# A change to a kernel

A Trainium2 kernel in raw Bass. Each change is traced through the code before it is run; then its result is given, and at the end why.

## The inputs

From the reference program:

~~~python
kernel_name = 'mk_metaformer_d1_conv_nchw256_r4_f57372'
_drawn_inputs = setup_inputs
def setup_inputs(seed: int=0):
    np.random.seed(seed)
    _w = jnp.asarray
    def _rec_inputs():
        import jax
        import jax.numpy as jnp
        _gk = jax.random.key(seed)
        x = -7.109e-05 + 0.9999 * jax.random.normal(jax.random.fold_in(_gk, 1), (16, 64, 32, 32), jnp.float32)
        return x
    x = _rec_inputs()
    def _L0_conv_setup():
        import jax, jax.numpy as jnp
        import numpy as np
        B, C, H, W_ = (16, 64, 32, 32)
        key = jax.random.key(seed)
        k1, k2 = jax.random.split(key)
        x = jax.random.normal(k1, (B, C, H, W_), dtype=jnp.float32)
        Wm = jax.random.normal(k2, (C, C), dtype=jnp.float32) * (1.0 / np.sqrt(C))
        b = jnp.zeros((C,), dtype=jnp.float32)
        return {'x': x, 'W': Wm, 'b': b}
    _L0_conv_all = _L0_conv_setup()
    _L0_conv_in = {k: v for k, v in _L0_conv_all.items() if k in ('W', 'b')}
    del _L0_conv_all
    def _L0_ffn_setup():
        import math
        import jax, jax.numpy as jnp
        import numpy as np
        CAPACITY_FACTOR = 1.25
        key = jax.random.key(seed)
        ks = jax.random.split(key, 5)
        B, L, D, F, E = (8, 2048, 64, 256, 8)
        h = jax.random.normal(ks[0], (B, L, D), dtype=jnp.float32)
        gate_w = jax.random.normal(ks[1], (D, E), dtype=jnp.float32) * 0.02
        gate_b = jnp.zeros((E,), dtype=jnp.float32)
        w1 = jax.random.normal(ks[2], (E, D, F), dtype=jnp.float32) * (1.0 / math.sqrt(D))
        b1 = jnp.zeros((E, F), dtype=jnp.float32)
        w2 = jax.random.normal(ks[3], (E, F, D), dtype=jnp.float32) * (1.0 / math.sqrt(F))
        b2 = jnp.zeros((E, D), dtype=jnp.float32)
        return {'h': h, 'gate_w': gate_w, 'gate_b': gate_b, 'w1': w1, 'b1': b1, 'w2': w2, 'b2': b2}
    _L0_ffn_all = _L0_ffn_setup()
    _L0_ffn_in = {k: v for k, v in _L0_ffn_all.items() if k in ('gate_w', 'gate_b', 'w1', 'b1', 'w2', 'b2')}
    del _L0_ffn_all
    return {'x': x, 'L0_conv_W': _L0_conv_in['W'], 'L0_conv_b': _L0_conv_in['b'], 'L0_ffn_gate_w': _L0_ffn_in['gate_w'], 'L0_ffn_gate_b': _L0_ffn_in['gate_b'], 'L0_ffn_w1': _L0_ffn_in['w1'], 'L0_ffn_b1': _L0_ffn_in['b1'], 'L0_ffn_w2': _L0_ffn_in['w2'], 'L0_ffn_b2': _L0_ffn_in['b2']}
def setup_inputs(seed=0):
    import zlib
    import numpy as np
    out = dict(_drawn_inputs(seed))
    spreads = {'L0_conv_b': (0.0, 0.529),
     'L0_ffn_gate_b': (0.0, 0.1),
     'L0_ffn_b1': (0.0, 0.8),
     'L0_ffn_b2': (0.0, 0.8)}
    factors = {}
    for name, (base, spread) in spreads.items():
        noise = np.random.default_rng([zlib.crc32(name.encode()), seed]).standard_normal(out[name].shape)
        drawn = base * np.exp(spread * noise) if base else spread * noise
        out[name] = jnp.asarray(drawn.astype(out[name].dtype))
    for name, factor in factors.items():
        out[name] = (out[name] * factor).astype(out[name].dtype)
    return out
~~~

## The kernel

This version passes the check below. Parts that the changes do not touch are left out, as marked.

~~~python
import concourse.bass as bass
from concourse import mybir
from contextlib import ExitStack
NB, C, HW = 16, 64, 1024
P = 128
NG = NB // 2
TT = HW // P
S = 2 * TT
E, F = 8, 256
NTOK = NB * HW
CAP = -(-NTOK * 5 // (4 * E))
SLOTS = E * CAP
ROW = C + 2
ST = CAP // P
UT = 4
NU = ST // UT
YB = 5
WP = 3 * F
SIDE = 32
RSQRT_SEED = float(0x5F3759DF)
class Group:
    def __init__(self, loop, offset):
        self.g = 2 * loop + offset
        self.u = offset % 2
        self.half = loop + offset // 2
class Turn:
    def __init__(self, loop, offset, front=True, back=True, ahead=True):
        self.i = 2 * loop + offset
        self.front = Group(loop, offset) if front else None
        self.back = Group(loop, offset - 1) if back else None
        self.ahead = Group(loop, offset + 1) if ahead else None
def unit_at(k, local):
    k, local = k + local // (2 * NU), local % (2 * NU)
    return k, local, 2 * NU * k + local, 2 * k + local // NU, local // NU, local % NU, local % 2
def build(nc, x, conv_w, conv_b, gate_w, gate_b, w1, b1, w2, b2, const, dft, out):
    fp32, bf16, u32, i32 = mybir.dt.float32, mybir.dt.bfloat16, mybir.dt.uint32, mybir.dt.int32
    ALU, ACT, AX = mybir.AluOpType, mybir.ActivationFunctionType, mybir.AxisListType
    slot_rows = nc.dram_tensor("slot_rows", (SLOTS, ROW), fp32, kind="Internal").ap()
    token_out = nc.dram_tensor("token_out", (NTOK, C), fp32, kind="Internal").ap()
    w_parts = nc.dram_tensor("w_parts", (E, P, WP), bf16, kind="Internal").ap()
    b_parts = nc.dram_tensor("b_parts", (3, E, C), bf16, kind="Internal").ap()
    x_rows = x.rearrange("b c h w -> (b c) (h w)")
    out_rows = out.rearrange("b c h w -> (b c) (h w)")
    with ExitStack() as ctx:
        def sb(name, shape, dt=fp32):
            return ctx.enter_context(nc.sbuf_tensor(name, shape, dt))
        def ps(name, shape):
            return ctx.enter_context(nc.psum_tensor(name, shape, fp32))
        def sem(name):
            return ctx.enter_context(nc.semaphore(name))
# ... lines 51 to 56 left out
        ident, centre, before, ones, dft_rows, own_q, scan_keep, e_less_8, token_of = views
# ... lines 58 to 77 left out
        ones3 = sb("ones3", [3, P], bf16)
        ident_b = sb("ident_b", [P, P], bf16)
        empty_row = sb("empty_row", [P, ST, ROW])
        zero_row = sb("zero_row", [P, S, C])
# ... lines 82 to 85 left out
        x1 = sb("x1", [P, S, C])
        x1_all = sb("x1_all", [P, NG, HW])
        x1T = sb("x1T", [P, HW])
        sq2 = sb("sq2", [P, S, C])
# ... lines 90 to 101 left out
        cf_exp = sb("cf_exp", [C, 2])
        cf_den = sb("cf_den", [C, 2])
        cf_col = sb("cf_col", [C, 2])
        sf_all = sb("sf_all", [P, 2, 4, TT])
        sf = sb("sf", [P, S])
        lg = sb("lg", [P, 2, E, TT])
        lgb = sb("lgb", [P, 2, E, TT])
        top = sb("top", [P, S])
        below = sb("below", [P, 2, E, TT])
        cand = sb("cand", [P, 2, E, TT])
        expo = sb("expo", [P, 2, E, TT])
        den = sb("den", [P, S])
        pick = sb("pick", [P, S])
        hot = sb("hot", [P, 2, E, TT])
        run = sb("run", [P, 2, E, TT])
        carry = sb("carry", [P, E])
        start = sb("start", [P, 2, E])
        place = sb("place", [P, 2, E, TT])
        own = sb("own", [P, 2, E, TT])
        rank = sb("rank", [P, S])
        slot_f = sb("slot_f", [P, S])
        over = sb("over", [P, S])
        token_f = sb("token_f", [P, S])
        rows = [sb(f"rows{i}", [P, S, ROW]) for i in range(2)]
        slots = [sb(f"slots{i}", [P, S], u32) for i in range(2)]
        slot_in = [sb(f"slot_in{i}", [P, ST, ROW]) for i in range(2)]
        x_split = [sb(f"x_split{i}", [P, ST, 3, C], bf16) for i in range(2)]
        x_rest = sb("x_rest", [P, ST, C])
        meta = [sb(f"meta{i}", [P, ST, 2]) for i in range(2)]
        xT = [sb(f"xT{i}", [P, 2, 4 * P], bf16) for i in range(2)]
        hid = [sb(f"hid{i}", [P, 2, 4 * P]) for i in range(2)]
        bad = sb("bad", [P, UT, C])
        neg = sb("neg", [P, UT, C])
        pos = sb("pos", [P, UT, C])
        edge = sb("edge", [P, UT, C])
        edge_free = sb("edge_free", [P, 1])
        pool_zero = sb("pool_zero", [P, 1])
        pool_tick = sb("pool_tick", [P, 1])
        ys = [sb(f"ys{i}", [P, UT, C]) for i in range(YB)]
        y_in = [x_in[i][:].rearrange("p (h t c) -> p h t c", h=2, t=TT) for i in range(2)]
        total = [sq1, xn]
        o_sb = [tile[:].rearrange("p s c -> p (s c)") for tile in (mix, sq2)]
        psX = ps("psX", [P, HW])
        psC = ps("psC", [P, HW])
        psD = ps("psD", [P, HW])
        psT = ps("psT", [P, 512])
        psM = ps("psM", [P, 512])
        psTb = psT[:].bitcast(bf16)
        p_freq = psT[0:4 * S, 0:2 * P]
        p_col = psT[0:C, 256:258]
        p_z = psT[0:C, 258:260]
        p_cf = psT[:, 0:P]
        p_sf = psM[:, 0:C]
        p_log = psM[:, P:2 * P]
        p_base = psD[:, 512:512 + 2 * E]
        p_sum = psD[:, 512 + 2 * E:512 + 3 * E]
        centre_in = sem("centre_in")
        const_in = sem("const_in")
        gw_zero = sem("gw_zero")
        zero_set = sem("zero_set")
        eps_set = sem("eps_set")
        ones_set = sem("ones_set")
        pool_ticked = sem("pool_ticked")
        weights_in = sem("weights_in")
        big_in = sem("big_in")
        setup_mm = sem("setup_mm")
        setup_done = sem("setup_done")
        empty_set = sem("empty_set")
        slot_init = sem("slot_init")
        token_init = sem("token_init")
        x_loaded = [sem(f"x_loaded{i}") for i in range(2)]
        x_centred = sem("x_centred")
        x_turned = sem("x_turned")
        squared1 = sem("squared1")
        squared2 = sem("squared2")
        xn_done = sem("xn_done")
        mean_done = sem("mean_done")
        col_mm = sem("col_mm")
        col_done = sem("col_done")
        freq_mm = sem("freq_mm")
        freq_done = sem("freq_done")
        cf_mm = sem("cf_mm")
        cf_exp_done = sem("cf_exp_done")
        sf_mm = sem("sf_mm")
        sf_read = sem("sf_read")
        cf_col_done = sem("cf_col_done")
        colb_done = sem("colb_done")
        cf_read = sem("cf_read")
        squares_summed = [sem(f"squares_summed{i}") for i in range(2)]
        log_done = [sem(f"log_done{i}") for i in range(2)]
        root_done = [sem(f"root_done{i}") for i in range(2)]
        mean_split = sem("mean_split")
        x1_done = sem("x1_done")
        x1_kept = sem("x1_kept")
        x1_turned = sem("x1_turned")
        x1T_done = sem("x1T_done")
        x1_centred = sem("x1_centred")
        logits_mm = sem("logits_mm")
        logits_read = sem("logits_read")
        below_done = sem("below_done")
        exp_done = sem("exp_done")
        numbered = sem("numbered")
        run_done = sem("run_done")
        base_mm = sem("base_mm")
        base_read = sem("base_read")
        rows_done = sem("rows_done")
        slots_done = sem("slots_done")
        rows_out = [sem(f"rows_out{i}") for i in range(2)]
        dve_step = sem("dve_step")
        first_slots = sem("first_slots")
        slot_loaded = [sem(f"slot_loaded{i}") for i in range(2)]
        w_loaded = [sem(f"w_loaded{i}") for i in range(2)]
        parts_done = sem("parts_done")
        parts_left = sem("parts_left")
        parts_kept = sem("parts_kept")
        x_part1 = sem("x_part1")
        x_left = sem("x_left")
        x_part2 = sem("x_part2")
        x_part3 = sem("x_part3")
        meta_done = sem("meta_done")
        b1_done = sem("b1_done")
        slots_turned = sem("slots_turned")
        xT_done = sem("xT_done")
        hid_mm = sem("hid_mm")
        hid_done = sem("hid_done")
        y_mm = sem("y_mm")
        y_read = sem("y_read")
        y_done = sem("y_done")
        y_out = [sem(f"y_out{i}") for i in range(YB)]
        y_loaded = [sem(f"y_loaded{i}") for i in range(2)]
        total_done = sem("total_done")
        out_turned = sem("out_turned")
        out_copied = sem("out_copied")
        stored = [sem(f"stored{i}") for i in range(2)]
        N_CONST = 2 * 16
        N_WEIGHTS = 6 * 16
        N_BIG = 3 * 16
        N_SETUP = 4
        FIRST_STEPS = 7
        TURN_STEPS = 25
        LAST_STEPS = 18
        SET_STEPS = 4
        A_STEPS = SET_STEPS + FIRST_STEPS + (NG - 1) * TURN_STEPS - 1 + LAST_STEPS
        def wait_past(engine, semaphore, value):
            if not isinstance(value, int) or value > 0:
                engine.wait_ge(semaphore, value)
        def each_turn(engine, body):
            body(Turn(0, 0, back=False))
            body(Turn(0, 1))
            body(Turn(0, 2))
            with engine.Fori(1, NG // 2 - 1) as k:
                for o in range(2):
                    body(Turn(k, 1 + o))
            body(Turn(0, NG - 1, ahead=False))
            body(Turn(0, NG, front=False, ahead=False))
        def each_pair(engine, body):
            body(0, False)
            with engine.Fori(1, E // 2 - 1) as k:
                body(k, False)
            body(E // 2 - 1, True)
        FIRST, OTHERS = slice(0, UT), slice(UT, ST)
        def pieces(k, u, cols):
            return 2 * k + u + (1 if cols.stop == UT else 2)
        block = ctx.enter_context(nc.Block())
        @block.sync
        def _(sp):
            sp.dma_start(kc[:, 0:2 * P], const[:, 0:2 * P]).then_inc(centre_in, 16)
            sp.dma_start(x_in[0][:], x_rows[0:P, :]).then_inc(x_loaded[0], 16)
            sp.dma_start(kc[:, 2 * P:], const[:, 2 * P:]).then_inc(const_in, 16)
            sp.dma_start(dft_cols[:], dft.rearrange("k (a n) -> k a n", a=2)).then_inc(const_in, 16)
            sp.dma_start(gb8[:], gate_b.partition_broadcast(P)).then_inc(weights_in, 16)
            sp.dma_start(cw[:], conv_w).then_inc(weights_in, 16)
            sp.dma_start(cb[:], conv_b.rearrange("(a n) -> a n", a=1)).then_inc(weights_in, 16)
# ... lines 275 to 283 left out
            def load_x(k, u):
                sp.wait_ge(x_turned, 2 * k + u + 1)
                sp.dma_start(x_in[u][:], x_rows[bass.ds((2 * k + u + 2) * P, P), :]).then_inc(x_loaded[u], 16)
            for u in range(2):
                load_x(0, u)
            for g in range(NG):
                sp.dma_start(token_out[g * S * P:(g + 1) * S * P, :].rearrange("(p j) c -> p j c", p=P),
                             zero_row[:]).then_inc(token_init, 16)
            for h in range(2):
                sp.dma_start(w1_all[h * C:(h + 1) * C, :, :], w1.rearrange("e d f -> d e f")).then_inc(big_in, 16)
            sp.dma_start(b2_all[:], b2).then_inc(big_in, 16)
            with sp.Fori(1, NG // 2 - 1) as k:
                for u in range(2):
                    load_x(k, u)
# ... lines 298 to 301 left out
            def load_slots(k, u):
                sp.dma_start(slot_in[u][:], slot_rows[bass.ds((2 * k + u) * CAP, CAP), :]
                             .rearrange("(p j) c -> p j c", p=P)).then_inc(slot_loaded[u], 16)
            def load_weights(k, u):
                e = 2 * k + u
                sp.dma_start(wp[u][:], w_parts[bass.ds(e, 1), :, :].rearrange("a p n -> (a p) n")).then_inc(w_loaded[u], 16)
                sp.dma_start(bp[u][:], b_parts[:, bass.ds(e, 1), :].rearrange("p a n -> p (a n)")).then_inc(w_loaded[u], 16)
                sp.dma_start(w2_in[u][:], w2[bass.ds(e, 1), :, :].rearrange("a (h f) c -> f (a h) c", h=2)).then_inc(w_loaded[u], 16)
# ... lines 310 to 312 left out
            for u in range(2):
                sp.wait_ge(rows_out[u], NG // 2 * S * 16)
            first = slot_rows[0:CAP, :].rearrange("(p j) c -> p j c", p=P)
            sp.dma_start(slot_in[0][:, 0:UT, :], first[:, 0:UT, :]).then_inc(first_slots, 16)
# ... lines 317 to 321 left out
                    load_slots(k + 1, u)
                    sp.wait_ge(y_mm, (2 * k + u + 1) * NU)
                    load_weights(k + 1, u)
            def load_y(g, u):
                sp.dma_start(y_in[u], token_out[bass.ds(g * S * P, S * P), :]
                             .rearrange("(h p t) c -> p h t c", h=2, p=P)).then_inc(y_loaded[u], 16)
            for b in range(YB):
                sp.wait_ge(y_out[b], E * UT * 16)
            for u in range(2):
                load_y(u, u)
            with sp.Fori(0, NG // 2 - 1) as k:
                for u in range(2):
                    sp.wait_ge(total_done, 2 * k + u + 1)
                    load_y(2 * k + u + 2, u)
            for u in range(2):
                sp.wait_ge(stored[u], NG // 2 * 16)
        @block.gpsimd
        def _(pool):
            pool.wait_ge(zero_set, 1)
            pool.wait_ge(slot_init, E * 16)
            def tick():
                nc.gpsimd.tensor_tensor(pool_tick[:], pool_zero[:], pool_zero[:], ALU.add).then_inc(pool_ticked, 1)
            def dispatch(T):
                G = T.back
                if G is None:
                    return
                wait_past(pool, pool_ticked, G.g)
                pool.wait_ge(slots_done, G.g + 1)
                pool.wait_ge(rows_done, G.g + 1)
                pool.wait_ge(numbered, G.g + 1)
                tick()
                for s in range(S):
                    pool.indirect_dma_start(
                        out=slot_rows, out_offset=bass.IndirectOffsetOnAxis(ap=slots[G.u][:, s:s + 1], axis=0),
                        in_=rows[G.u][:, s, :], in_offset=None,
                        bounds_check=SLOTS - 1, oob_is_err=False).then_inc(rows_out[G.u], 16)
            each_turn(pool, dispatch)
            pool.wait_ge(token_init, NG * 16)
            with pool.Fori(0, E // 2) as k:
                for local in range(2 * NU):
                    u, j = local // NU, local % NU
                    pool.wait_ge(pool_ticked, 2 * NU * k + local + NG)
                    pool.wait_ge(y_done, 2 * NU * k + local + 1)
                    tick()
                    ids = meta[u][:].bitcast(u32)
                    for i in range(UT):
                        n = UT * j + i
                        pool.indirect_dma_start(
                            out=token_out, out_offset=bass.IndirectOffsetOnAxis(ap=ids[:, n, 1:2], axis=0),
                            in_=ys[local % YB][:, i, :], in_offset=None,
                            bounds_check=NTOK - 1, oob_is_err=False).then_inc(y_out[local % YB], 16)
        @block.scalar
        def _(act):
            act.preload_act_table_set("natural_log_exp_and_others")
            def square_ahead(G):
                act.wait_ge(x_centred, G.g + 1)
                wait_past(act, squares_summed[0], G.g)
                nc.scalar.activation(sq1[:].rearrange("p s c -> p (s c)"), psC[:], ACT.Square).then_inc(squared1, 1)
            def rough_root(G, norm):
                act.wait_ge(squares_summed[norm], G.g + 1)
                nc.scalar.activation(logvar[norm][:], squares[norm][:], ACT.Ln, bias=eps[norm][:, 0:1],
                                     scale=1.0 / C).then_inc(log_done[norm], 1)
                act.wait_ge(log_done[norm], G.g + 1)
                nc.scalar.activation(root[norm][:], logvar[norm][:], ACT.Exp, scale=-0.5).then_inc(root_done[norm], 1)
            def a_turn(T):
                i = T.i
                if T.front:
                    act.wait_ge(col_mm, i + 1)
                    nc.scalar.copy(col[:], p_col).then_inc(col_done, 1)
                if T.back:
                    rough_root(T.back, 1)
                if T.front:
                    act.wait_ge(freq_mm, i + 1)
                    nc.scalar.copy(row_freq[:], p_freq).then_inc(freq_done, 1)
                    nc.scalar.activation(cf_exp[:], p_z, ACT.Exp, bias=ncb[:, 0:1], scale=-1.0).then_inc(cf_exp_done, 1)
                    act.wait_ge(cf_col_done, i + 1)
                    nc.scalar.copy(colb[:], cf_col[:].unsqueeze(2).to_broadcast([C, 2, P])).then_inc(colb_done, 1)
                if T.back:
                    act.wait_ge(below_done, i)
# ... lines 401 to 403 left out
                for half in range(2):
                    if T.front:
                        act.wait_ge(x1_turned, 2 * i + half + 1)
                        nc.scalar.copy(x1T[:, 512 * half:512 * (half + 1)], psT[:]).then_inc(x1T_done, 1)
                    if T.ahead and half == 0:
                        rough_root(T.ahead, 0)
                if T.front:
# ... lines 411 to 425 left out
            each_turn(act, a_turn)
            act.wait_ge(big_in, N_BIG)
            w1p = wp_all[:].rearrange("p e (a f) -> p e a f", a=3)
            nc.scalar.copy(w1p[:, :, 0, :], w1_all[:])
            nc.scalar.copy(w1p[C:P, :, 2, :], w1_all[C:P, :, :])
            nc.scalar.copy(bp_all[:, 0, :], b2_all[:]).then_inc(parts_done, 1)
            act.wait_ge(parts_left, 2)
            nc.scalar.copy(w1p[:, :, 1, :], w1_all[:])
            nc.scalar.copy(bp_all[:, 1, :], b2_all[:]).then_inc(parts_done, 1)
            def split_slots(k, u, part, cols=slice(0, ST)):
                if part == 1:
                    if cols.stop == UT:
                        act.wait_ge(first_slots, 16)
                    else:
                        act.wait_ge(slot_loaded[u], 16 * (k + 1))
                    wait_past(act, slots_turned, (2 * k + u - 1) * NU)
                    nc.scalar.copy(x_split[u][:, cols, 1, :], slot_in[u][:, cols, 0:C]).then_inc(x_part1, 1)
                else:
                    act.wait_ge(x_left, pieces(k, u, cols))
                    nc.scalar.copy(x_split[u][:, cols, 0, :], x_rest[:, cols, :]).then_inc(x_part2, 1)
            def take_turned(k, local):
                k, local, n, e, u, j, w = unit_at(k, local)
                act.wait_ge(slots_turned, n + 1)
                wait_past(act, hid_mm, n - 1)
                nc.scalar.copy(xT[w][:].rearrange("p a n -> p (a n)"), psTb).then_inc(xT_done, 1)
            def relu(k, local):
                k, local, n, e, u, j, w = unit_at(k, local)
                if j == 0:
                    act.wait_ge(b1_done, e + 1)
                act.wait_ge(hid_mm, n + 1)
                wait_past(act, y_mm, n - 1)
                for half in range(2):
                    last = nc.scalar.activation(hid[w][:, half, :], (psX, psC)[w][:, 512 * half:512 * (half + 1)],
                                                ACT.Relu, bias=b1_in[u][:, half:half + 1])
                last.then_inc(hid_done, 1)
            for part in (1, 2):
                split_slots(0, 0, part, FIRST)
            for part in (1, 2):
                split_slots(0, 0, part, OTHERS)
            take_turned(0, 0)
            take_turned(0, 1)
            relu(0, 0)
            def pair(k, last):
                for local in range(2 * NU):
                    if not last or local + 1 < 2 * NU:
                        relu(k, local + 1)
                    if not last or local + 2 < 2 * NU:
                        take_turned(k, local + 2)
                    nk, nu = (k, 1) if local < NU else (k + 1, 0)
                    if local % NU in (0, 1) and not (last and local >= NU):
                        split_slots(nk, nu, 1 + local % NU)
            each_pair(act, pair)
            def c_group(G):
                act.wait_ge(out_turned, G.g + 1)
                nc.scalar.copy(o_sb[G.u].rearrange("q (p t) -> q t p", t=TT),
                               (psX, psC)[G.u][:].rearrange("q (t p) -> q t p", t=TT)).then_inc(out_copied, 1)
                act.wait_ge(out_copied, G.g + 1)
                act.dma_start(out_rows[bass.ds(G.g * P, P), :], o_sb[G.u]).then_inc(stored[G.u], 16)
            for g in range(2):
                c_group(Group(0, g))
            with act.Fori(1, NG // 2) as k:
                for o in range(2):
                    act.wait_ge(stored[o], k * 16)
                    c_group(Group(k, o))
        @block.vector
        def _(dve):
            nc.vector.memset(gw[:], 0.0).then_inc(gw_zero, 1)
            for norm, value in enumerate((1e-6, 1e-5)):
                nc.vector.memset(eps[norm][:], value).then_inc(eps_set, 1)
            nc.vector.memset(zero_row[:], 0.0).then_inc(empty_set, 1)
            nc.vector.memset(empty_row[:], 1.0).then_inc(empty_set, 1)
            nc.vector.memset(pool_zero[:], 0.0).then_inc(zero_set, 1)
            nc.vector.memset(carry[:], 0.0).then_inc(dve_step, 1)
            dve.wait_ge(weights_in, N_WEIGHTS)
            nc.vector.tensor_copy(gb[:], gb8[:].unsqueeze(1).unsqueeze(3).to_broadcast([P, 2, E, TT])).then_inc(dve_step, 1)
            dve.wait_ge(const_in, N_CONST)
            nc.vector.tensor_copy(token_f[:], token_of).then_inc(dve_step, 1)
            nc.vector.memset(ones3[:], 1.0).then_inc(ones_set, 1)
            nc.vector.tensor_copy(ident_b[:], ident).then_inc(ones_set, 1)
            dve.wait_ge(dve_step, SET_STEPS - 1)
            class Steps:
                def __init__(self, base):
                    self.base, self.n = base, 0
                def done(self, instruction):
                    instruction.then_inc(dve_step, 1)
                    self.n += 1
                    return self.n
                def wait(self, n):
                    dve.wait_ge(dve_step, self.base + n)
            def sum_squares(st, i, norm, eps_value):
                nc.vector.tensor_reduce(squares[norm][:], (sq1, sq2)[norm][:], AX.X, ALU.add).then_inc(
                    squares_summed[norm], 1)
                dve.wait_ge(squares_summed[norm], i + 1)
                return st.done(nc.vector.tensor_scalar(variance[norm][:], squares[norm][:], 1.0 / C, eps_value,
                                                       ALU.mult, ALU.add))
            def newton_step(st, i, norm):
                y, q = root[norm][:], newton[norm][:]
                dve.wait_ge(root_done[norm], i + 1)
                st.wait(st.done(nc.vector.tensor_tensor(q, y, y, ALU.mult)))
                st.wait(st.done(nc.vector.scalar_tensor_tensor(q, q, -0.5, variance[norm][:], ALU.mult, ALU.mult)))
                st.wait(st.done(nc.vector.scalar_tensor_tensor(rstd[norm][:], q, 1.5, y, ALU.add, ALU.mult)))
            def over_c(tile):
                return tile.unsqueeze(2).to_broadcast([P, S, C])
            def thc(tile):
                return tile.rearrange("p (t h) c -> p t h c", h=2)
            def ht_e(tile):
                return tile[:].rearrange("p h e t -> p h t e")
            def th(tile):
                return tile[:].rearrange("p (t h) -> p h t", h=2)
            def over_e(tile):
                return th(tile).unsqueeze(2).to_broadcast([P, 2, E, TT])
            def a_turn(T):
                if isinstance(T.i, int) and T.i == 0:
                    st = Steps(SET_STEPS)
                else:
                    st = Steps(SET_STEPS + FIRST_STEPS + TURN_STEPS * (T.i - 1) - (0 if T.front else 1))
                i = T.i
                if T.front:
# ... lines 544 to 548 left out
                    dve.wait_ge(mean_done, i + 1)
                    nc.vector.tensor_tensor(mean_q[:], mean_n[:].unsqueeze(1).to_broadcast([P, 4, S]),
                                            own_q.unsqueeze(2).to_broadcast([P, 4, S]), ALU.mult).then_inc(mean_split, 1)
                if T.back:
                    dve.wait_ge(squared2, 2 * i)
                    sum_squares(st, i - 1, 1, 1e-5)
                if T.back:
                    u = T.back.u
                    newton_step(st, i - 1, 1)
                    wait_past(dve, rows_out[u], T.back.half * S * 16)
                    nc.vector.tensor_tensor(rows[u][:, :, 0:C], psD[:].rearrange("p (s c) -> p s c", c=C),
                                            over_c(rstd[1][:]), ALU.mult).then_inc(rows_done, 1)
                    dve.wait_ge(logits_mm, i)
                    nc.vector.tensor_tensor(
                        lg[:].rearrange("p h e t -> p t h e"), p_log.rearrange("p (t h e) -> p t h e", t=TT, h=2),
                        rstd[1][:].rearrange("p (t h) -> p t h", h=2).unsqueeze(3).to_broadcast([P, TT, 2, E]),
                        ALU.mult).then_inc(logits_read, 1)
                    nc.vector.tensor_copy(rows[u][:].bitcast(u32)[:, :, C + 1], token_f[:]).then_inc(numbered, 1)
# ... lines 567 to 589 left out
                if T.front:
                    dve.wait_ge(sf_mm, i + 1)
                    nc.vector.tensor_tensor(
                        sf_all[:], p_sf.rearrange("p (h q t) -> p h q t", h=2, q=4),
                        own_q.unsqueeze(1).unsqueeze(3).to_broadcast([P, 2, 4, TT]), ALU.mult).then_inc(sf_read, 1)
                    dve.wait_ge(sf_read, i + 1)
                    st.wait(st.done(nc.vector.tensor_reduce(th(sf), sf_all[:].rearrange("p h q t -> p h t q"),
                                                            AX.X, ALU.add)))
                    dve.wait_ge(cf_mm, i + 1)
                    nc.vector.tensor_tensor(
                        thc(mix[:]), p_cf.rearrange("p (h c) -> p h c", h=2).unsqueeze(1).to_broadcast([P, TT, 2, C]),
                        thc(over_c(sf[:])), ALU.add).then_inc(cf_read, 1)
                    dve.wait_ge(cf_read, i + 1)
                    mixed = st.done(nc.vector.tensor_tensor(mix[:], mix[:], xn[:], ALU.mult))
                if T.front:
                    st.wait(mixed)
                    dve.wait_ge(x_turned, i + 1)
                    wait_past(dve, x1_kept, i)
                    nc.vector.tensor_tensor(x1[:], mix[:], psX[:].rearrange("p (s c) -> p s c", c=C),
                                            ALU.add).then_inc(x1_done, 1)
                if T.ahead:
                    dve.wait_ge(squared1, i + 2)
                    sum_squares(st, i + 1, 0, 1e-6)
                if T.back:
                    dve.wait_ge(base_mm, i)
                    st.wait(st.done(nc.vector.tensor_tensor(
                        start[:], p_base.rearrange("p (h e) -> p h e", h=2),
                        carry[:].unsqueeze(1).to_broadcast([P, 2, E]), ALU.add)))
                    nc.vector.tensor_tensor(carry[:], carry[:], p_sum, ALU.add).then_inc(base_read, 1)
                    st.wait(st.done(nc.vector.tensor_tensor(
                        place[:], run[:], start[:].unsqueeze(3).to_broadcast([P, 2, E, TT]), ALU.add)))
                    st.wait(st.done(nc.vector.tensor_tensor(own[:], place[:], hot[:], ALU.mult)))
                    st.wait(st.done(nc.vector.tensor_reduce(th(rank), ht_e(own), AX.X, ALU.add)))
# ... lines 623 to 644 left out
            nc.vector.tensor_tensor(bp_all[:, 2, :], b2_all[:], bp_all[:, 1, :], ALU.subtract).then_inc(parts_left, 1)
            def split_slots(k, u, part, cols=slice(0, ST)):
                if part == 1:
                    dve.wait_ge(x_part1, pieces(k, u, cols))
                    wait_past(dve, x_part3, pieces(k, u, cols) - 1)
                    nc.vector.tensor_tensor(x_rest[:, cols, :], slot_in[u][:, cols, 0:C], x_split[u][:, cols, 1, :],
                                            ALU.subtract).then_inc(x_left, 1)
                else:
                    dve.wait_ge(x_part2, pieces(k, u, cols))
                    nc.vector.tensor_tensor(x_split[u][:, cols, 2, :], x_rest[:, cols, :], x_split[u][:, cols, 0, :],
                                            ALU.subtract).then_inc(x_part3, 1)
            def note(k, u):
                e = 2 * k + u
                dve.wait_ge(slot_loaded[u], 16 * (k + 1))
                for b in range(YB):
                    wait_past(dve, y_out[b], (e - 1) * UT * 16)
                nc.vector.tensor_copy(meta[u][:], slot_in[u][:, :, C:C + 2]).then_inc(meta_done, 1)
            def bias_ahead(k, u):
                nc.vector.tensor_copy(b1_in[u][:], b1_cols[:, bass.ds((2 * k + u) * 2, 2)]).then_inc(b1_done, 1)
            def scaled(k, local, st):
                k, local, n, e, u, j, w = unit_at(k, local)
                b = local % YB
                y = ys[b]
                dve.wait_ge(y_mm, n + 1)
                dve.wait_ge(meta_done, e + 1)
                wait_past(dve, y_out[b], e * UT * 16)
                nc.vector.tensor_tensor(
                    y[:], psD[:, 512 * w:512 * w + UT * C].rearrange("p (i c) -> p i c", c=C),
                    meta[u][:, UT * j:UT * (j + 1), 0:1].to_broadcast([P, UT, C]), ALU.mult).then_inc(y_read, 1)
            def guard(k, local, st):
                k, local, n, e, u, j, w = unit_at(k, local)
                y = ys[local % YB]
                dve.wait_ge(y_read, n + 1)
                nc.vector.tensor_scalar(bad[:], y[:], 0.0, 0.0, ALU.mult, ALU.not_equal)
                nc.vector.tensor_scalar(neg[:], y[:], 0.0, -1e4, ALU.is_lt, ALU.mult)
                st.wait(st.done(nc.vector.tensor_scalar(pos[:], y[:], 0.0, 1e4, ALU.is_gt, ALU.mult)))
                st.wait(st.done(nc.vector.tensor_tensor(edge[:], neg[:], pos[:], ALU.add)))
            def replace(k, local):
                k, local, n, e, u, j, w = unit_at(k, local)
                flat = "p i c -> p (i c)"
                nc.vector.copy_predicated(ys[local % YB][:].rearrange(flat), bad[:].bitcast(u32).rearrange(flat),
                                          edge[:].rearrange(flat)).then_inc(y_done, 1)
            for cols in (FIRST, OTHERS):
                for part in (1, 2):
                    split_slots(0, 0, part, cols)
            bias_ahead(0, 0)
            note(0, 0)
            def pair(k, last):
                for local in range(2 * NU):
                    st = Steps(A_STEPS + 2 * (2 * NU * k + local))
                    scaled(k, local, st)
                    guard(k, local, st)
                    nk, nu = (k, 1) if local < NU else (k + 1, 0)
                    ahead = not (last and local >= NU)
                    if ahead and local % NU in (0, 1):
                        split_slots(nk, nu, 1 + local % NU)
                    else:
                        nc.vector.memset(edge_free[:], 0.0)
                    replace(k, local)
                    if ahead and local % NU == 0:
                        bias_ahead(nk, nu)
                    if ahead and local % NU == 4:
                        note(nk, nu)
            each_pair(dve, pair)
            def c_group(G):
                dve.wait_ge(y_loaded[G.u], 16 * (G.half + 1))
                wait_past(dve, out_turned, G.g - 1)
                nc.vector.tensor_tensor(
                    total[G.u][:].rearrange("p (t h) c -> p h t c", h=2),
                    x1_all[:, bass.ds(G.g, 1), :].rearrange("p a (t h c) -> p (a h) t c", t=TT, h=2),
                    y_in[G.u], ALU.add).then_inc(total_done, 1)
            for g in range(2):
                dve.wait_ge(y_loaded[g], 16)
                nc.vector.tensor_tensor(
                    total[g][:].rearrange("p (t h) c -> p h t c", h=2),
                    x1_all[:, g, :].rearrange("p (t h c) -> p h t c", t=TT, h=2),
                    y_in[g], ALU.add).then_inc(total_done, 1)
            with dve.Fori(1, NG // 2) as k:
                for o in range(2):
                    c_group(Group(k, o))
        @block.tensor
        def _(pe):
            def pixels(G):
                return x_in[G.u][:].rearrange("q (p t) -> q t p", t=TT)
            def centre_ahead(G, half):
                if half == 0:
                    pe.wait_ge(x_loaded[G.u], 16 * (G.half + 1))
                    wait_past(pe, xn_done, G.g)
                for t in range(half * TT // 2, (half + 1) * TT // 2):
                    last = nc.tensor.matmul(psC[:, t * P:(t + 1) * P], pixels(G)[:, t, :], centre, start=True, stop=True)
                if half == 1:
                    last.then_inc(x_centred, 1)
            def a_turn(T):
                i = T.i
                if T.front:
                    pe.wait_ge(xn_done, i + 1)
                    wait_past(pe, x1T_done, 2 * i)
                    for h in range(2):
                        last = nc.tensor.matmul(p_col[:, h:h + 1], xn[0:1, h, :], ones[0:1, 0:1], start=True, stop=True)
                    last.then_inc(col_mm, 1)
                if T.back:
                    pe.wait_ge(sf_read, i)
                    for t in range(TT):
                        last = nc.tensor.matmul(p_log[:, t * 2 * E:(t + 1) * 2 * E], x1T[:, t * P:(t + 1) * P], cgw[:],
                                                start=True, stop=True)
                    last.then_inc(logits_mm, 1)
                if T.ahead:
                    centre_ahead(T.ahead, 0)
                if T.front:
                    pe.wait_ge(mean_split, i + 1)
                    pe.wait_ge(col_done, i + 1)
                    nc.tensor.matmul(p_freq, mean_q[:].rearrange("p q s -> p (q s)"), dft_rows, start=True, stop=True)
                    nc.tensor.matmul(p_z, cwT[:], col[:], start=True, stop=True).then_inc(freq_mm, 1)
                if T.ahead:
                    centre_ahead(T.ahead, 1)
                if T.front:
                    wait_past(pe, x1_done, i)
                    for t in range(TT):
                        last = nc.tensor.transpose(psX[:, t * P:(t + 1) * P], pixels(T.front)[:, t, :], ident)
                    last.then_inc(x_turned, 1)
                    pe.wait_ge(freq_done, i + 1)
                    wait_past(pe, logits_read, i)
                    for a in range(2):
                        last = nc.tensor.matmul(p_sf, row_freq[:, a * P:(a + 1) * P], dft_cols[:, a, :],
                                                start=(a == 0), stop=(a == 1))
                    last.then_inc(sf_mm, 1)
                    pe.wait_ge(colb_done, i + 1)
                    for h in range(2):
                        last = nc.tensor.matmul(p_cf[:, h * C:(h + 1) * C], colb[:, h, :], ident[0:C, 0:C],
                                                start=True, stop=True)
                    last.then_inc(cf_mm, 1)
                if T.back:
                    pe.wait_ge(run_done, i)
                    pe.wait_ge(rows_done, i)
                    counts = run[:].rearrange("p h e t -> p (h e) t")[:, :, TT - 1]
                    nc.tensor.matmul(p_base[:, 0:E], before, counts[:, 0:E], start=True, stop=True)
                    nc.tensor.matmul(p_base[:, E:], before, counts[:, E:], start=True, stop=False)
                    nc.tensor.matmul(p_base[:, E:], ones, counts[:, 0:E], start=False, stop=True)
                    nc.tensor.matmul(p_sum, ones, counts[:, 0:E], start=True, stop=False)
                    nc.tensor.matmul(p_sum, ones, counts[:, E:], start=False, stop=True).then_inc(base_mm, 1)
                if T.front:
                    pe.wait_ge(x1_done, i + 1)
                    def turn_half(half):
                        for a in range(TT // 2):
                            t = half * TT // 2 + a
                            last = nc.tensor.transpose(psT[:, a * P:(a + 1) * P],
                                                       x1[:, 2 * t:2 * t + 2, :].rearrange("p s c -> p (s c)"), ident)
                        last.then_inc(x1_turned, 1)
                    def centre_half(half):
                        for t in range(half * TT // 2, (half + 1) * TT // 2):
                            last = nc.tensor.matmul(psD[:, t * P:(t + 1) * P], x1T[:, t * P:(t + 1) * P], centre,
                                                    start=True, stop=True)
                        last.then_inc(x1_centred, 1)
                    turn_half(0)
# ... lines 799 to 808 left out
            pe.wait_ge(weights_in, N_WEIGHTS)
            nc.tensor.matmul(psM[:, 0:2 * E], centre, gw[:], start=True, stop=True).then_inc(setup_mm, 1)
            nc.tensor.transpose(psM[0:C, 64:64 + C], cw[:], ident[0:C, 0:C]).then_inc(setup_mm, 1)
            nc.tensor.matmul(psM[0:C, 128:129], cb[:], ones[0:1, 0:1], start=True, stop=True).then_inc(setup_mm, 1)
            nc.tensor.transpose(psM[:, 256:256 + 2 * E], b1_rows[:], ident[0:2 * E, 0:2 * E]).then_inc(setup_mm, 1)
            pe.wait_ge(setup_done, N_SETUP)
            each_turn(pe, a_turn)
            def turn(k, local):
                k, local, n, e, u, j, w = unit_at(k, local)
                if isinstance(n, int) and n == 0:
                    pe.wait_ge(x_part3, 1)
                elif isinstance(n, int) and n == 1:
                    pe.wait_ge(x_part3, 2)
                elif j == 0:
                    pe.wait_ge(x_part3, e + 2)
                wait_past(pe, xT_done, n)
                for kind in range(2):
                    for i in range(UT):
                        at = 512 * kind + P * i
                        last = nc.tensor.transpose(psTb[:, at:at + P],
                                                   x_split[u][:, UT * j + i, kind:kind + 2, :]
                                                   .rearrange("p a c -> p (a c)"), ident_b[:])
                last.then_inc(slots_turned, 1)
            def up(k, local):
                k, local, n, e, u, j, w = unit_at(k, local)
                if j == 0:
                    pe.wait_ge(w_loaded[u], 48 * (k + 1))
                pe.wait_ge(xT_done, n + 1)
                wait_past(pe, hid_done, n - 1)
                for half in range(2):
                    for part in range(3):
                        at = F * part + P * half
                        last = nc.tensor.matmul((psX, psC)[w][:, 512 * half:512 * (half + 1)], wp[u][:, at:at + P],
                                                xT[w][:, part // 2, :], start=(part == 0), stop=(part == 2))
                last.then_inc(hid_mm, 1)
            def down(k, local):
                k, local, n, e, u, j, w = unit_at(k, local)
                pe.wait_ge(hid_done, n + 1)
                wait_past(pe, y_read, n - 1)
                for i in range(UT):
                    o = psD[:, 512 * w + C * i:512 * w + C * (i + 1)]
                    nc.tensor.matmul(o, ones3[:], bp[u][:], start=True, stop=False)
                    for half in range(2):
                        last = nc.tensor.matmul(o, hid[w][:, half, P * i:P * (i + 1)], w2_in[u][:, half, :],
                                                start=False, stop=(half == 1))
                last.then_inc(y_mm, 1)
            pe.wait_ge(ones_set, 2)
            turn(0, 0)
            turn(0, 1)
            up(0, 0)
            def pair(k, last):
                for local in range(2 * NU):
                    if not last or local + 1 < 2 * NU:
                        up(k, local + 1)
                    if not last or local + 2 < 2 * NU:
                        turn(k, local + 2)
                    down(k, local)
            each_pair(pe, pair)
            def c_group(G):
                pe.wait_ge(total_done, G.g + 1)
                for t in range(TT):
                    last = nc.tensor.transpose((psX, psC)[G.u][:, t * P:(t + 1) * P],
                                               total[G.u][:, 2 * t:2 * t + 2, :].rearrange("p s c -> p (s c)"), ident)
                last.then_inc(out_turned, 1)
            for g in range(2):
                c_group(Group(0, g))
            with pe.Fori(1, NG // 2) as k:
                for o in range(2):
                    pe.wait_ge(out_copied, 2 * k + o - 1)
                    c_group(Group(k, o))
_INS = ["x", "L0_conv_W", "L0_conv_b", "L0_ffn_gate_w", "L0_ffn_gate_b", "L0_ffn_w1", "L0_ffn_b1", "L0_ffn_w2",
        "L0_ffn_b2"]
def constants():
    import numpy as np
    p = np.arange(P)
    ident = np.eye(P)
    same_half = (p[:, None] // C == p[None, :] // C)
    centre = ident - same_half / C
    before = (p[:, None] < p[None, :]).astype(float)
    ones = np.ones((P, P))
    i, q = p // 4, p % 4
    turns = 2 * np.pi / SIDE
    angle = turns * np.outer(i, i)
    rows = np.stack([np.cos(angle), np.sin(angle)], 1) / C
    own_q = (q[:, None] == np.arange(4)[None, :]).astype(float)
    keep = np.broadcast_to(np.arange(TT) != 0, (2 * E, TT)).reshape(1, -1).repeat(P, 0).astype(float)
    e_less_8 = np.broadcast_to((np.arange(E) - E)[None, :, None], (2, E, TT)).reshape(1, -1).repeat(P, 0)
    t, h = np.arange(S) // 2, np.arange(S) % 2
    token = TT * p[:, None] + t[None, :] + HW * h[None, :]
    const = np.concatenate([ident, centre, before, ones, rows.reshape(P, -1), own_q, keep, e_less_8, token], 1)
# ... lines 899 to 905 left out
def kernel(**inputs):
# ... lines 907 to 913 left out
    for name, a in [(n, inputs[n]) for n in _INS] + [("const", const), ("dft", dft)]:
        a = _np.ascontiguousarray(a)
        arrays[f"in_{name}_dram"] = a
        args.append(nc.dram_tensor(f"in_{name}_dram", a.shape, _mybir.dt.from_np(a.dtype), kind="ExternalInput").ap())
    args.append(nc.dram_tensor("out_dram", (NB, C, 32, 32), _mybir.dt.float32, kind="ExternalOutput").ap())
# ... lines 919 to 922 left out
~~~

## The check

Each version is built for the chip and then run in the instruction-level simulator with its race detector on. The run must end, and the outputs must be finite and agree with the reference within bounds. A version can fail by a data race, a semaphore race, a deadlock, NaN or inf, wrong values, a read of memory that it has not written, or a refusal by the build. The simulator fills memory that was never written with NaN and refuses most reads of bytes that still belong to an earlier tile.

## Change 1, to the kernel above

~~~diff
--- before.py
+++ after.py
@@ -136,6 +136,7 @@
         edge = sb("edge", [P, UT, C])
         edge_free = sb("edge_free", [P, 1])
         pool_zero = sb("pool_zero", [P, 1])
+        pool_mark = sb("pool_mark", [P, 1])
         pool_tick = sb("pool_tick", [P, 1])
         ys = [sb(f"ys{i}", [P, UT, C]) for i in range(YB)]
         y_in = [x_in[i][:].rearrange("p (h t c) -> p h t c", h=2, t=TT) for i in range(2)]
@@ -161,6 +162,7 @@
         zero_set = sem("zero_set")
         eps_set = sem("eps_set")
         ones_set = sem("ones_set")
+        all_sent = sem("all_sent")
         pool_ticked = sem("pool_ticked")
         weights_in = sem("weights_in")
         big_in = sem("big_in")
@@ -234,6 +236,7 @@
         out_copied = sem("out_copied")
         stored = [sem(f"stored{i}") for i in range(2)]
         N_CONST = 2 * 16
+        WARM = 16
         N_WEIGHTS = 6 * 16
         N_BIG = 3 * 16
         N_SETUP = 4
@@ -356,6 +359,7 @@
                         in_=rows[G.u][:, s, :], in_offset=None,
                         bounds_check=SLOTS - 1, oob_is_err=False).then_inc(rows_out[G.u], 16)
             each_turn(pool, dispatch)
+            nc.gpsimd.memset(pool_mark[:], 0.0).then_inc(all_sent, 1)
             pool.wait_ge(token_init, NG * 16)
             with pool.Fori(0, E // 2) as k:
                 for local in range(2 * NU):
@@ -460,11 +464,11 @@
                 last.then_inc(hid_done, 1)
             for part in (1, 2):
                 split_slots(0, 0, part, FIRST)
-            for part in (1, 2):
-                split_slots(0, 0, part, OTHERS)
             take_turned(0, 0)
+            split_slots(0, 0, 1, OTHERS)
+            relu(0, 0)
+            split_slots(0, 0, 2, OTHERS)
             take_turned(0, 1)
-            relu(0, 0)
             def pair(k, last):
                 for local in range(2 * NU):
                     if not last or local + 1 < 2 * NU:
@@ -684,10 +688,10 @@
                 flat = "p i c -> p (i c)"
                 nc.vector.copy_predicated(ys[local % YB][:].rearrange(flat), bad[:].bitcast(u32).rearrange(flat),
                                           edge[:].rearrange(flat)).then_inc(y_done, 1)
+            bias_ahead(0, 0)
             for cols in (FIRST, OTHERS):
                 for part in (1, 2):
                     split_slots(0, 0, part, cols)
-            bias_ahead(0, 0)
             note(0, 0)
             def pair(k, last):
                 for local in range(2 * NU):
@@ -853,11 +857,20 @@
                                                 start=False, stop=(half == 1))
                 last.then_inc(y_mm, 1)
             pe.wait_ge(ones_set, 2)
+            pe.wait_ge(all_sent, 1)
+            for _ in range(WARM):
+                nc.tensor.matmul(psX[:, 0:4 * P], ident_b[:], ident_b[:].unsqueeze(1).to_broadcast([P, 4, P]),
+                                 start=True, stop=True)
             turn(0, 0)
+            up(0, 0)
             turn(0, 1)
-            up(0, 0)
             def pair(k, last):
                 for local in range(2 * NU):
+                    if isinstance(k, int) and k == 0 and local == 0:
+                        down(0, 0)
+                        up(0, 1)
+                        turn(0, 2)
+                        continue
                     if not last or local + 1 < 2 * NU:
                         up(k, local + 1)
                     if not last or local + 2 < 2 * NU:
~~~

### Trace

1. The hunks in order.
 - `pool_mark`, a new [P, 1] fp32 SBUF tensor.
 - `all_sent`, a new semaphore.
 - `WARM = 16`.
 - Pool: a memset of `pool_mark` after `each_turn`, incrementing `all_sent`.
 - ACT: the prologue after the FIRST pieces becomes take_turned 0, split part 1 OTHERS, relu 0, split part 2 OTHERS, take_turned 1.
 - DVE: `bias_ahead(0, 0)` moves ahead of the splits.
 - PE: waits `all_sent`, issues 16 matmuls into `psX[:, 0:512]`, then turn 0, up 0, turn 1. In `pair`, k=0 local 0 becomes down 0, up 1, turn 2.

2. Sizes: CAP = 16384·5/32 = 2560, ST = 20, NU = 5, 2·NU = 10. FIRST is rows 0–3, OTHERS rows 4–19. `pool_mark` adds one tiny tensor. About a hundred semaphores are printed, and the Trainium skill's overview gives 256 per core. Growth is small on both counts.

3. Pool marker: can PE hang on `all_sent >= 1`? Pool reaches the memset after issuing the last dispatch, which waits `slots_done`, `rows_done` and `numbered` at 8. Those come from DVE in turn NG, fed by PE's matmuls of the same turn (`base_mm`), all before PE's new wait. Nothing in `dispatch` awaits PE's second phase. The memset operand is SBUF, legal for GpSimd. Only one increment exists, so the wait has one way to be met. `pool_mark` is never read. No cycle.

4. Warm matmuls: operands. `ident_b` is bf16 [P, P], written by the DVE `tensor_copy` whose increment makes `ones_set` 2; PE waits for 2 just before. The moving view is [P, 4, P] with a zero step on the middle dim, 512 columns; the output is 512 fp32, 2 KiB, one bank by the Trainium skill's PSUM page. Partition dim is an ordinary step. The output is written as a 2-D view of equal element count; no printed line shows the builder objecting, and the element order agrees.

5. Warm matmuls: does anyone still read psX bank 0? The printed phase-one reader is `x1[:], mix[:], psX[:]`, incrementing `x1_done`. In the last front turn PE runs `pe.wait_ge(x1_done, i + 1)`, i = 7, so all 8 reads are complete. Lines of `a_turn` are partly left out, and the verdict does not rest on them. The next reader is relu 0, after `hid_mm >= 1`, which is attached to the last matmul of up 0. PE matmuls complete in program order, as the TensorE page states, so the warm writes are finished too. up 0 begins both halves with `start=(part == 0)`, which clears the written bits and overwrites; no warm value survives.

6. ACT and DVE prologue by values. Could relu 0 now deadlock with DVE? relu 0 waits `b1_done >= 1`. If `bias_ahead` had stayed after the splits, DVE would be waiting for `x_part2 >= 2`, which ACT gives only after relu 0. The moved `bias_ahead(0, 0)` closes exactly that: DVE raises `b1_done` to 1 first. Its source `b1_cols` is written in lines left out; PE's setup transpose feeds it and PE waits `setup_done` at `N_SETUP` before any turn, while DVE waited on PE results throughout `each_turn`. If that write is among the four setup completions, as the count of four `setup_mm` suggests, the order is transitive, and it does not lean on the later splits. `b1_in[0]` has no earlier reader in this phase.

7. The chain forward:
 - ACT part 1 FIRST gives `x_part1` 1; DVE `x_left` 1; ACT `x_part2` 1; DVE `x_part3` 1.
 - PE turn 0 waits `x_part3 >= 1`; `slots_turned` 1. ACT take 0: `xT_done` 1.
 - PE up 0 waits `w_loaded[0] >= 48`, `xT_done >= 1`; `hid_mm` 1.
 - ACT part 1 OTHERS waits `slot_loaded[0] >= 16`; `x_part1` 2. DVE needs `x_part3 >= 1`, has it; `x_left` 2.
 - ACT relu 0: `hid_done` 1. ACT part 2: `x_part2` 2. DVE: `x_part3` 2.
 - PE turn 1 waits `x_part3 >= 2` and `xT_done >= 1`; `slots_turned` 2. ACT take 1: `xT_done` 2.
 Apart from the two load waits (`w_loaded[0]`, `slot_loaded[0]`), every wait named here is satisfied by something earlier in this list. `pieces(0, 0, OTHERS)` is 2 and FIRST gives 1, and increments still come in that order.

8. Can up 0 stall because weights are loaded late? The initial weight loads are in left-out lines, in the region after `load_weights` or before the loop. The printed loop trip issues weights for k+1 only after `y_mm`, so the k=0 loads must precede it in either version; no printed wait ties them to turn 1.

9. PE first pair trip. down 0 waits `hid_done >= 1`, available; `y_read` wait is -1, skipped. It reads `hid[0]`, `w2_in[0]` and `bp[0]`, the last two covered by 48. It writes psD bank 0; the rows multiply that read it was waited for through `rows_done` in turn NG. `y_mm` 1. up 1 waits `xT_done >= 2`, writes psC, gives `hid_mm` 2. turn 2 waits `xT_done >= 2` before overwriting psT; its rows 8–11 were finished by `x_part3` 2, already awaited at turn 1. `slots_turned` 3. The `continue` skips the ordinary body, so nothing runs twice.

10. Meeting the unchanged loops. ACT local 0: relu 1 on `hid_mm >= 2`; take 2 on `slots_turned >= 3` and `hid_mm >= 1`; split part 1 for u=1, `x_part1` 3. DVE local 0: scaled on `y_mm >= 1` and `meta_done >= 1`, then split on `x_part1 >= 3`. PE local 1: up 2 on `xT_done >= 3`, `hid_done >= 1`, so psX is free after relu 0; turn 3; down 1 on `hid_done >= 2`, writing psD bank 1. That bank held `p_base`; the DVE reads came before its later `x_part3` increments, with step waits between. down 2 needs `y_read >= 1`, given by scaled 0.

11. Middle and last trips: in the loop k is a register, so the `isinstance` test is false; k=3 is an int but not 0. Both use the old body. Totals of `hid_mm`, `y_mm` and `slots_turned` are one per unit, 40 each, and the DVE step base is untouched.

12. Weighing: no fault followed. The riskiest new access is the warm write into psX, closed by `pe.wait_ge(x1_done, i + 1)` before it and by `start=(part == 0)` in up 0 after it. The riskiest reorder, relu 0 ahead of the OTHERS split, is closed by the moved `bias_ahead(0, 0)`. What remains is the builder's view of the broadcast moving operand. The forecast is a pass.

Verdict before the run: it passes the check (chance of passing: 88 in 100).

### Result

The version passed the check.

## Why change 1 passed

A near version failed with a semaphore race:

~~~text
SemaphoreRace: PE (I-3111) waits for semaphore $156 rows_out1 >= 960, which can be met by Pool (I-538) (incremented it to 784), Pool (I-541) (incremented it to 800), Pool (I-544) (incremented it to 816), Pool (I-547) (incremented it to 832), Pool (I-550) (incremented it to 848), Pool (I-553) (incremented it to 864), Pool (I-556) (incremented it to 880), Pool (I-559) (incremented it to 896), Pool (I-562) (incremented it to 912), Pool (I-565) (incremented it to 928), Pool (I-568) (incremented it to 944), Pool (I-571) (incremented it to 960) and also by Pool (I-550) (incremented it to 848), Pool (I-553) (incremented it to 864), Pool (I-556) (incremented it to 880), Pool (I-559) (incremented it  [cut]
~~~

From that version to this one:

~~~diff
--- before.py
+++ after.py
@@ -137,4 +137,5 @@
         edge_free = sb("edge_free", [P, 1])
         pool_zero = sb("pool_zero", [P, 1])
+        pool_mark = sb("pool_mark", [P, 1])
         pool_tick = sb("pool_tick", [P, 1])
         ys = [sb(f"ys{i}", [P, UT, C]) for i in range(YB)]
@@ -162,4 +163,5 @@
         eps_set = sem("eps_set")
         ones_set = sem("ones_set")
+        all_sent = sem("all_sent")
         pool_ticked = sem("pool_ticked")
         weights_in = sem("weights_in")
@@ -358,4 +360,5 @@
                         bounds_check=SLOTS - 1, oob_is_err=False).then_inc(rows_out[G.u], 16)
             each_turn(pool, dispatch)
+            nc.gpsimd.memset(pool_mark[:], 0.0).then_inc(all_sent, 1)
             pool.wait_ge(token_init, NG * 16)
             with pool.Fori(0, E // 2) as k:
@@ -686,8 +689,8 @@
                 nc.vector.copy_predicated(ys[local % YB][:].rearrange(flat), bad[:].bitcast(u32).rearrange(flat),
                                           edge[:].rearrange(flat)).then_inc(y_done, 1)
+            bias_ahead(0, 0)
             for cols in (FIRST, OTHERS):
                 for part in (1, 2):
                     split_slots(0, 0, part, cols)
-            bias_ahead(0, 0)
             note(0, 0)
             def pair(k, last):
@@ -855,5 +858,5 @@
                 last.then_inc(y_mm, 1)
             pe.wait_ge(ones_set, 2)
-            pe.wait_ge(rows_out[1], (NG // 2 * S - 4) * 16)
+            pe.wait_ge(all_sent, 1)
             for _ in range(WARM):
                 nc.tensor.matmul(psX[:, 0:4 * P], ident_b[:], ident_b[:].unsqueeze(1).to_broadcast([P, 4, P]),
~~~

PE may not start its warm matmuls until one event, so the wait needs a semaphore value that only one set of increments can reach. `nc.gpsimd.memset(pool_mark[:], 0.0).then_inc(all_sent, 1)` is the only increment of `all_sent`, so `pe.wait_ge(all_sent, 1)` has one way to be met.

The near version waited for `rows_out[1]` at (4·16 − 4)·16 = 960 out of 4·16·16 = 1024. Its message shows 960 reached by Pool DMAs I-538 to I-571, and also by a set that begins at I-550. Likely that set includes some of the last four DMAs; the text is cut. The rule comes from the message, and the Trainium skill's DMA page supports it: DMAs in flight that share a semaphore finish independently, so a partial total names no particular ones. SP's wait for the full `NG // 2 * S * 16` is met only when all have landed.

The other easy break is `relu(0, 0)` before `split_slots(0, 0, 2, OTHERS)` on ACT. The moved `bias_ahead(0, 0)` raises `b1_done` first. By the code, the near version, with `bias_ahead` after the splits, would also have deadlocked: DVE at `x_part2` 2, ACT at `b1_done` 1 (not run).

On a chip. No chip run of this version is shown, and a pass in the simulator leaves that open.

The trace in hindsight. The forecast was right. Step 3 decided the semaphore question: "Only one increment exists, so the wait has one way to be met". Step 6 closed the deadlock that the ACT reorder would otherwise cause. The recount agrees: 20 slot rows per partition, 5 units per expert, 40 units in all, and `pieces` giving 1, 2, then 3.

Step 6 rests on left-out lines for the write of `b1_cols`, and step 8 for the first weight loads. In step 10 the `p_sum` read raises `base_read`, whose waiter is not printed; the step rests on the DVE's later `x_part3` increments instead. The pass settles step 4's doubt about the 2-D output against the broadcast operand for the build and the simulator.

To carry over. When a wait is added on a semaphore that several DMAs in flight raise, check that its value is the full total of those ordered neither after the wait nor after the increments it counts; a partial count of DMAs in flight together names no particular ones. When work is moved ahead on one engine, check that each semaphore it awaits is raised before the partner engine waits for what now comes later.
